# A change to a kernel

A Trainium2 kernel in raw Bass. Each change is traced through the code before it is run; then its result is given, and at the end why.

## The inputs

The reference program's inputs, by name, type and shape:

~~~text
x: float32 [8, 256, 128]
ctx_1024: float32 [8, 256, 128]
mask_B_ik0: int32 [8]
mask_BxS2_bk0: bool [8, 256]
L0_attn_q_w: float32 [128, 128]
L0_attn_k_w: float32 [128, 128]
L0_attn_v_w: float32 [128, 128]
L0_attn_o_w: float32 [128, 128]
L0_attn_q_b: float32 [128]
L0_attn_k_b: float32 [128]
L0_attn_v_b: float32 [128]
L0_attn_o_b: float32 [128]
L0_attn_ln_q_g: float32 [128]
L0_attn_ln_q_b: float32 [128]
L0_attn_ln_k_g: float32 [128]
L0_attn_ln_k_b: float32 [128]
L0_attn_ln_v_g: float32 [128]
L0_attn_ln_v_b: float32 [128]
L0_attn_beta_param: float32 [16]
L0_xattn_wq: float32 [128, 128]
L0_xattn_bq: float32 [128]
L0_xattn_wk: float32 [128, 128]
L0_xattn_bk: float32 [128]
L0_xattn_wv: float32 [128, 128]
L0_xattn_bv: float32 [128]
L0_xattn_wo: float32 [128, 128]
L0_xattn_bo: float32 [128]
L0_xattn_pos_bias: float32 [256, 256]
L0_xattn_gamma: float32 [128]
L0_xattn_beta: float32 [128]
L0_xattn_w1: float32 [128, 512]
L0_xattn_b1: float32 [512]
L0_xattn_w2: float32 [512, 128]
L0_xattn_b2: float32 [128]
L0_ffn_router_w: float32 [8, 128]
L0_ffn_rg: float32 [8, 128, 512]
L0_ffn_ru: float32 [8, 128, 512]
L0_ffn_rd: float32 [8, 512, 128]
L0_ffn_sg: float32 [128, 1024]
L0_ffn_su: float32 [128, 1024]
L0_ffn_sd: float32 [1024, 128]
L1_attn_q_w: float32 [128, 128]
L1_attn_k_w: float32 [128, 128]
L1_attn_v_w: float32 [128, 128]
L1_attn_conv_q_w: float32 [128, 4]
L1_attn_conv_k_w: float32 [128, 4]
L1_attn_conv_v_w: float32 [128, 4]
L1_attn_b_w: float32 [128, 8]
L1_attn_mix_w: float32 [128, 8]
L1_attn_mix_b: float32 [8]
L1_attn_mix_bias: float32 [8]
L1_attn_o_norm_w: float32 [16]
L1_attn_o_w: float32 [128, 128]
L1_xattn_w_q: float32 [1024, 128]
L1_xattn_b_q: float32 [1024]
L1_xattn_w_k: float32 [1024, 128]
L1_xattn_b_k: float32 [1024]
L1_xattn_w_v: float32 [1024, 128]
L1_xattn_b_v: float32 [1024]
L1_xattn_w_o: float32 [128, 1024]
L1_xattn_b_o: float32 [128]
L1_ffn_gate_w: float32 [8, 128]
L1_ffn_gate_b: float32 [8]
L1_ffn_w1: float32 [8, 128, 256]
L1_ffn_b1: float32 [8, 256]
L1_ffn_w2: float32 [8, 256, 128]
L1_ffn_b2: float32 [8, 128]
L2_attn_slope_rate: float32 [8, 1, 1]
L2_attn_qkvu_w: float32 [512, 128]
L2_attn_qkvu_b: float32 [512]
L2_attn_out_w: float32 [128, 128]
L2_attn_out_b: float32 [128]
L2_attn_theta: float32 [8, 1, 16]
L2_xattn_rms_scale: float32 [128]
L2_xattn_q_w: float32 [4, 128, 32]
L2_xattn_kv_w: float32 [2, 1, 128, 32]
L2_xattn_out_w: float32 [4, 32, 128]
L2_ffn_clip_x: float32 [1]
L2_ffn_clip_down: float32 [1]
L2_ffn_w_gate: float32 [352, 128]
L2_ffn_w_up: float32 [352, 128]
L2_ffn_w_down: float32 [128, 352]
L3_attn_Wq: float32 [128, 128]
L3_attn_bq: float32 [128]
L3_attn_Wk: float32 [128, 128]
L3_attn_bk: float32 [128]
L3_attn_Wv: float32 [128, 128]
L3_attn_bv: float32 [128]
L3_attn_Wo: float32 [128, 128]
L3_attn_bo: float32 [128]
L3_xattn_Wq: float32 [128, 128]
L3_xattn_bq: float32 [128]
L3_xattn_Wk: float32 [128, 128]
L3_xattn_bk: float32 [128]
L3_xattn_Wv: float32 [128, 128]
L3_xattn_bv: float32 [128]
L3_xattn_Wo: float32 [128, 128]
L3_xattn_bo: float32 [128]
L3_ffn_in_proj_w: float32 [384, 128]
L3_ffn_in_proj_b: float32 [384]
L3_ffn_out_proj_w: float32 [128, 128]
L3_ffn_out_proj_b: float32 [128]
L3_ffn_ln1_g: float32 [128]
L3_ffn_ln1_b: float32 [128]
L3_ffn_ln2_g: float32 [128]
L3_ffn_ln2_b: float32 [128]
L3_ffn_wg: float32 [128, 8]
L3_ffn_w1: float32 [8, 128, 512]
L3_ffn_b1: float32 [8, 512]
L3_ffn_w2: float32 [8, 512, 128]
L3_ffn_b2: float32 [8, 128]
~~~

## The kernel

This version passes the check below. Parts that the changes do not touch are left out, as marked.

~~~python
import numpy as np
import concourse.bass as bass
from concourse import mybir
F32 = mybir.dt.float32
BF16 = mybir.dt.bfloat16
I32 = mybir.dt.int32
U8 = mybir.dt.uint8
U32 = mybir.dt.uint32
ACT = mybir.ActivationFunctionType
ALU = mybir.AluOpType
AX = mybir.AxisListType
P = 128
B, S = 8, 256
N = B * S
CH = 512
NC = N // CH
# ... lines 17 to 20 left out
        self.sem = nc.alloc_semaphore(name)
        self.base = 0
    def at(self, n):
        return self.base + n
    def advance(self, n):
        self.base += n
class Chain:
    def __init__(self, eng, sem):
        self.eng, self.sem, self.n = eng, sem, 0
    def link(self, ins):
        self.n += 1
        ins.then_inc(self.sem, 1)
        self.eng.wait_ge(self.sem, self.n)
    def step(self, ins):
        self.n += 1
        ins.then_inc(self.sem, 1)
    def all_but(self, last):
        if self.n > last:
            self.eng.wait_ge(self.sem, self.n - last)
    def clear(self):
        if self.n:
            self.eng.wait_ge(self.sem, self.n)
            self.eng.sem_clear(self.sem)
            self.n = 0
class Core:
    SIGNALS = [
        "loaded", "loaded_ahead", "stored", "var_ready", "centred", "squared", "normed", "rooted", "inverted", "spread", "copied",
        "product_ready", "product_taken", "product_taken_v", "staged", "proj_ready", "proj_taken_v",
        "scores_ready", "scores_max", "probs_ready", "sums_inverted", "probs_picked", "probs_turned", "turned_copied", "turned_copied_s", "qk_ready", "qk_taken", "v_ready", "v_taken", "out_added",
        "mixed_ready", "mixed_taken", "out_turned", "out_copied", "out_product",
        "aux_pe", "aux_v", "aux_s", "aux_p", "aux_pe2", "aux_v2", "aux_s2", "aux_p2", "aux_pe3", "aux_v3", "aux_s3",
        "big_loaded", "rows_normed", "shift_spread", "shifts_ready", "weights_folded", "lengths_ready", "rows_copied",
        "banded_by_scalar", "banded_by_pool", "softened", "heads_picked", "heads_scaled", "zeros_made", "slots_cleared", "logits_ready", "tokens_turned", "tokens_copied", "power_ready",
        "route_centred", "route_exp", "experts_chosen", "counted", "slots_chosen", "slots_loaded", "slots_loaded_late",
        "slots_turned", "slots_copied", "gate_ready", "up_ready", "gate_done", "up_copied", "hidden_by_pool",
        "hidden_by_vector", "hidden_used", "shared_added", "rows_ready", "scales_ready",
        "gate_logits", "convolved", "permuted", "tokens_kept_s", "tokens_kept_v", "gates_shifted", "gates_ready",
        "keys_turned", "sizes_turned", "values_turned", "keys_kept", "pairs_by_pool", "sizes_kept", "keys_scaled", "coupled",
# ... lines 59 to 65 stand in the diff
        self.sig = {n: Signal(nc, n) for n in self.SIGNALS}
        self.dispatched = [Signal(nc, f"dispatched_{j}") for j in range(2)]
        self.rows_stored = [Signal(nc, f"rows_stored_{j}") for j in range(2)]
        self.gathered = [Signal(nc, f"gathered_{i}") for i in range(NC)]
        self.rest_ready = [Signal(nc, f"rest_ready_{z}") for z in range(2)]
        self.update_ready = [Signal(nc, f"update_ready_{z}") for z in range(2)]
        self.state_grown = [Signal(nc, f"state_grown_{z}") for z in range(2)]
        self.state_kept = [Signal(nc, f"state_kept_{z}") for z in range(2)]
        self.base_kept = [Signal(nc, f"base_kept_{z}") for z in range(2)]
        self.state_added = [Signal(nc, f"state_added_{z}") for z in range(2)]
        self.known_ready = [Signal(nc, f"known_ready_{z}") for z in range(2)]
        self.part_scaled = [Signal(nc, f"part_scaled_{z}") for z in range(2)]
        self.keep, self.shift = nc.alloc_sbuf_tensor("kept_values", [P, B], F32), nc.alloc_sbuf_tensor("mean_values", [P, B], F32)
        self.rates = nc.alloc_sbuf_tensor("decay_rates", [P, 8], F32)
        rows = E * int(1.25 * N / E)
# ... lines 81 to 85 left out
        self.psum = nc.alloc_psum_tensor("psum", [P, 8, CH], F32)
        self.X = nc.alloc_sbuf_tensor("residual", [P, N], F32)
        self.CT = nc.alloc_sbuf_tensor("context", [P, N], F32)
        self.HN = nc.alloc_sbuf_tensor("normed_input", [P, N], F32)
        self.T = nc.alloc_sbuf_tensor("tiles", [P, 4, N], F32)
# ... lines 91 to 98 left out
    def w(self, name):
        pack, off, shape = self.slots[name]
        t = self.small if pack == "small" else self.big
        n = int(np.prod(shape[1:]))
        off += self.pack_base[pack] if pack != "small" else 0
        return shaped(t[:, off:off + n], shape[1:])
# ... lines 105 to 114 left out
        self.core, self.off = core, 0
    def take(self, *dims):
        n = int(np.prod(dims))
        a = self.core.work[:, self.off:self.off + n]
        self.off += n
        assert self.off <= self.core.work_words, (self.off, self.core.work_words)
        return shaped(a, dims)
def start_loads(c, loads):
    nc = c.nc
    with nc.Block() as block:
        @block.sync
        def _(sp):
            for sig, dst, src in loads:
                sp.dma_start(dst, src).then_inc(sig.sem, 16)
    for sig, _, _ in loads:
        sig.advance(16)
def pack_load(c, sig, pack, lo=0, hi=None):
    words, at = c.packs[pack], c.pack_base[pack]
# ... lines 133 to 138 left out
        def _(sp):
            sp.wait_ge(sig.sem, sig.base)
def norm_stage(c, src, dst, eps, centre=True, gain=None, shift=None, times=None):
    nc = c.nc
    a = Arena(c)
    HF = CH // 2
    sq, std, inv, warm = a.take(N), a.take(2, HF), a.take(2, HF), a.take(1)
    avg, G = c.w("average"), P // NC
    ch = [slice(i * CH, (i + 1) * CH) for i in range(NC)]
# ... lines 148 to 150 left out
    spread = [6, 7, 0, 1, 2, 3, 4, 6]
    with nc.Block() as block:
        @block.tensor
        def _(pe):
# ... lines 155 to 170 left out
            for n in range(2 * NC):
# ... lines 172 to 177 left out
                nc.tensor.matmul(c.psum[:, spread[n], 0:HF], avg[group[n % 4], :], inv[group[n % 4], n // 4, :],
                                 start=True, stop=True, tile_position=(n % 4 * G, 0)).then_inc(c.spread.sem, 1)
        @block.vector
        def _(dve):
# ... lines 182 to 184 left out
            def scale(n):
# ... lines 186 to 203 left out
        def _(act):
# ... lines 205 to 230 left out
            if gain is not None:
                for i in range(NC):
                    act.wait_ge(c.normed.sem, c.normed.at(2 * i + 2))
                    nc.scalar.activation(dst[:, ch[i]], dst[:, ch[i]], ACT.Identity, scale=gain,
                                         bias=0.0 if shift is None else shift)
# ... lines 236 to 243 left out
def project_stage(c, jobs):
# ... lines 245 to 252 left out
    with nc.Block() as block:
# ... lines 254 to 266 left out
        def _(act):
            for n, (i, j) in enumerate(steps):
                if by_vector[n]:
                    continue
                _, _, bias, func, out, _ = jobs[j]
                act.wait_ge(c.product_ready.sem, c.product_ready.at(n + 1))
                nc.scalar.activation(out[:, i * CH:(i + 1) * CH], c.psum[:, n % 8, :], func or ACT.Identity,
                                     bias=0.0 if bias is None else bias).then_inc(c.product_taken.sem, 1)
        @block.vector
        def _(dve):
            for n, (i, j) in enumerate(steps):
                if not by_vector[n]:
                    continue
                _, _, bias, func, out, res = jobs[j]
# ... lines 281 to 287 left out
def attention_stage(c, H, dh, q_src, k_src, v_src, wq, bq, wk, bk, wv, bv, wo, bo, scale=1.0,
# ... lines 289 to 295 left out
    NG = H // 2
    vg = P // (2 * dh)
    vw = dh if shared_kv else P
    U = 4
    rows = 32 if dh < 32 else dh
# ... lines 301 to 316 left out
    turned = a.take(2, 2, 2, S)
# ... lines 318 to 324 left out
    ident = c.w("identity")
# ... lines 326 to 329 left out
    def scores(g):
        return pair(g).rearrange("p a (q k) -> p (a q) k", k=S)
# ... lines 332 to 335 left out
    mixed = None if still_values else c.psum[:, 6, 0:U * ve].rearrange("p (u d) -> p u d", d=ve)
# ... lines 337 to 363 left out
    def engine(eng, step, chain=None):
# ... lines 365 to 373 left out
    with nc.Block() as block:
# ... lines 375 to 400 left out
        def _(pe):
            def step(it, t, ok):
                g = t - 1
                if ok(g):
# ... lines 405 to 409 left out
                    for u in range(U):
# ... lines 411 to 416 left out
                        mm = nc.tensor.matmul(scores(g)[:, u, 0:seen(u)], lhs, rhs[:, 0:seen(u)], start=True, stop=True,
                                              tile_position=(base, 0))
# ... lines 419 to 515 left out
        def _(act):
            def step(it, t, ok):
# ... lines 518 to 524 left out
                if g < W and starts_tile(g):
                    i = g % NG // gpt
                    for n, (dst, b, src) in enumerate(((kb, bk, 6), (qb, bq, 7))):
                        act.wait_ge(c.qk_ready.sem, c.qk_ready.base + it * 2 * per["q"] + 2 * tile_n(g) + n + 1)
                        nc.scalar.activation(dst[:, tile_n(g) % 2, :], bank(src)[:, 0:S], ACT.Identity,
                                             bias=0.0 if b is None else b[:, i:i + 1]).then_inc(c.qk_taken.sem, 1)
# ... lines 531 to 555 left out
                elif ok(g):
# ... lines 557 to 559 left out
                    for u in range(U):
                        src = raw[:, g % 2, u, 0:seen(u)] if mask else scores(g)[:, u, :]
                        ins = nc.scalar.activation(probs[:, g % 2, u, 0:seen(u)], src, ACT.Exp,
                                                   bias=nbias[:, g % 2, u:u + 1], scale=scale,
# ... lines 564 to 685 left out
    _, values = banded_heads_buffers(c)
    with nc.Block() as block:
        @block.gpsimd
        def _(pool):
            nc.gpsimd.memset(zeros, 0.0).then_inc(c.zeros_made.sem, 1)
        @block.vector
        def _(dve):
            nc.vector.memset(values, 0.0).then_inc(c.aux_v.sem, 1)
            dve.wait_ge(c.aux_v.sem, c.aux_v.at(1))
            nc.vector.memset(values.rearrange("p b t h e -> p (b t h) e")[:, :, 8:9], 1.0)
        @block.sync
        def _(sp):
            sp.wait_ge(c.zeros_made.sem, c.zeros_made.at(1))
            sp.dma_start(c.slots_in.rearrange("(p r) x -> p (r x)", p=P), zeros).then_inc(c.slots_cleared.sem, 16)
# ... lines 700 to 703 left out
    top = c.work_words
# ... lines 705 to 723 left out
    inv = a.take(2, CH)
# ... lines 725 to 728 left out
    biases, rows = (bias_q, bias_k), (q, k)
    head_rows = c.w("L0a_head_rows")
    ident, ones, avg = c.w("identity"), c.w("ones"), c.w("average")
    wq, wk, wv, wo, bo = (c.w("L0a_" + s) for s in ("wq", "wk", "wv", "wo", "bo"))
    G = P // NC
    ch = [slice(i * CH, (i + 1) * CH) for i in range(NC)]
    band = [slice(i * 32, (i + 1) * 32) for i in range(4)]
# ... lines 736 to 841 left out
            def project(b):
                pe.wait_ge(c.out_copied.sem, c.out_copied.at(b + 1))
                nc.tensor.matmul(c.psum[:, 7, 0:S], wo, oT[:, b % 2, :], start=True, stop=True) \
                    .then_inc(c.out_product.sem, 1)
# ... lines 846 to 967 left out
        def _(dve):
            nc.vector.tensor_tensor(dst[:, lo], one[:, lo], other[:, lo], ALU.add)
        @block.gpsimd
        def _(pool):
            nc.gpsimd.tensor_tensor(dst[:, hi], one[:, hi], other[:, hi], ALU.add)
def sequence_pipeline(eng, step, depth, chain=None):
# ... lines 974 to 976 left out
    pairs = (B - first) // 2
# ... lines 978 to 1006 left out
    ident = c.w("identity")
# ... lines 1008 to 1060 left out
        def _(pool):
            def step(l, s, has):
                if has(0):
                    pool.wait_ge(c.aux_s2.sem, c.aux_s2.base + l + 1)
                    nc.gpsimd.tensor_tensor(ekv[:, s], ek[:, s], v[:, bass.ds(l * S, S)], ALU.mult) \
                        .then_inc(c.aux_p.sem, 1)
            sequence_pipeline(pool, step, 2)
# ... lines 1068 to 1107 left out
E = 8
NT = N // P
# ... lines 1110 to 1113 left out
def route_stage(c, src, router, bias, w_b, a, mode, capacity=None, w_t=None):
    nc = c.nc
    ident = c.w("identity")
    logits, p, t1, t2, first, second, weight, chosen = [a.take(NT, E) for _ in range(8)]
    before = a.take(NT, E)
# ... lines 1119 to 1123 left out
    def over(x):
        return x.unsqueeze(2).broadcast_to([P, NT, E])
# ... lines 1126 to 1143 left out
        def _(pool):
            if w_t is not None:
                nc.gpsimd.memset(w_t, 0.0)
            nc.gpsimd.memset(w_b[0], 0.0).then_inc(c.aux_p.sem, 1)
# ... lines 1148 to 1221 left out
def expert_stage(c, src, experts, w_b, a, out_bias=None, w_t=None):
# ... lines 1223 to 1353 left out
    ident = c.w("identity")
# ... lines 1355 to 1380 left out
    def over(x):
        return x.unsqueeze(2).broadcast_to([P, NT, E])
# ... lines 1383 to 1390 left out
        kind, e, _ = units[n]
# ... lines 1392 to 1722 left out
def delta_tokens(c, k, v, squares, kt, vt, gates, lengths, inv, sizes):
    nc = c.nc
    H = 8
# ... lines 1726 to 1747 left out
                    mm = nc.tensor.transpose(bank(n)[:, i, :], src[:, lo:lo + P], c.w("identity"))
# ... lines 1749 to 1785 left out
def delta_solve(c, kt, vt, sizes, sizes_r, k_r, X, tri, pair, own):
    nc = c.nc
    D, C = 16, 8
    NCH = P // C
    SHARE = 12
    ident = c.w("identity")
# ... lines 1792 to 1795 left out
    BY_POOL = (1, 2)
# ... lines 1797 to 1803 left out
    def product(eng, back, earlier):
        return eng.tensor_tensor(pair[back].rearrange("p (d n i) -> p d n i", d=D, n=NCH), keys[:, :, :, back:],
                                 earlier[:, :, :, 0:C - back], ALU.mult)
# ... lines 1807 to 1810 left out
        at = 0 if lo == 0 else 3 * CH
# ... lines 1812 to 1841 left out
        def _(act):
            for g in range(4):
                act.wait_ge(c.keys_turned.sem, c.keys_turned.at(g + 1))
                nc.scalar.copy(k_r[:, 4 * g:4 * g + 4, :], bank(1 + g)).then_inc(c.keys_kept.sem, 1)
# ... lines 1846 to 1906 left out
def delta_layouts(c, X, w_t, w_f, values, padded, masks):
    nc = c.nc
    D = 16
    ident = c.w("identity")
# ... lines 1911 to 1950 left out
        def _(act):
            for g in range(12):
                if by_scalar[g]:
                    act.wait_ge(c.columns_turned.sem, c.columns_turned.at(g + 1))
                    nc.scalar.copy(place(g), out_bank(g)).then_inc(c.columns_kept_s.sem, 1)
        @block.vector
        def _(dve):
            for g in range(12):
                if not by_scalar[g]:
                    dve.wait_ge(c.columns_turned.sem, c.columns_turned.at(g + 1))
                    nc.vector.tensor_copy(place(g), out_bank(g)).then_inc(c.columns_kept_v.sem, 1)
# ... lines 1962 to 1980 left out
    rows = c.w("L1a_rows")
    own_heads = c.w("L1a_own_heads").unsqueeze(1).broadcast_to([P, 4, P])
    band = [slice(32 * r, 32 * r + 32) for r in range(4)]
# ... lines 1984 to 2120 left out
def delta_outputs(c, k, q_odd, q_even, U, padded, masks, probs, oT, inv_q, gates, vt, o_t, squares, sums):
    nc = c.nc
    H, D = 8, 16
    ident = c.w("identity")
    band = [slice(32 * r, 32 * r + 32) for r in range(4)]
# ... lines 2126 to 2129 left out
    def scores(j):
        return c.psum[:, j, 0:3 * P].rearrange("p (a x) -> p a x", x=P)
# ... lines 2132 to 2135 left out
    def mixed(b):
        return c.psum[:, 4 + b % 2, 0:S]
    turned = c.psum[:, 6, 0:S].rearrange("p (t x) -> p t x", x=P)
# ... lines 2139 to 2258 left out
def delta_finish(c, o_t, sums, inv, o_f, weighted):
    nc = c.nc
    H, D = 8, 16
    ident, weight = c.w("identity"), c.w("L1a_onorm")
    blocks = o_f.rearrange("p (g j t r s) -> p g j t r s", j=4, t=2, r=4, s=32)
    inv4 = inv.rearrange("p (t b h) -> p t b h", t=2, b=B)
    bank = [c.psum[:, j, :].rearrange("p (g t r s) -> p g t r s", g=2, t=2, s=32) for j in range(4)]
# ... lines 2266 to 2272 left out
        for lo, at, count in moves(j):
# ... lines 2274 to 2277 left out
        def _(act):
            act.wait_ge(c.norms_summed.sem, c.norms_summed.base)
            nc.scalar.activation(sums, sums, ACT.Sqrt, scale=1.0 / D, bias=c.w("eps5")).then_inc(c.rooted.sem, 1)
            for n, j in enumerate((1, 3)):
                act.wait_ge(c.out_turned.sem, c.out_turned.at(j + 1))
                for dst, src in place(j):
                    nc.scalar.activation(dst, src, ACT.Identity, scale=weight)
# ... lines 2285 to 2305 left out
        def _(pool):
            pool.wait_ge(c.keep_ready.sem, c.keep_ready.at(1))
            for b in range(B):
                seq = slice(b * S, (b + 1) * S)
                nc.gpsimd.tensor_scalar(weighted[:, seq], c.CT[:, seq], c.keep[:, b:b + 1], c.shift[:, b:b + 1], ALU.mult,
                                        ALU.add)
        @block.tensor
        def _(pe):
            for j in range(4):
                pe.wait_ge(c.heads_scaled.sem, c.heads_scaled.at(2 * j + 2))
                for n in range(4):
                    mm = nc.tensor.transpose(c.psum[:, j, n * P:(n + 1) * P], o_t[:, n % 2, j + 4 * (n // 2), :], ident)
                mm.then_inc(c.out_turned.sem, 1)
    for s, n in ((c.rooted, 1), (c.heads_scaled, B), (c.out_turned, 4), (c.keep_ready, 1)):
        s.advance(n)
def layer1_attention(c):
    D = 16
# ... lines 2323 to 2333 left out
    k_r, X = words(2 * N, D, P), words(3 * N, 2 * D, P)
    U, padded = words(4 * N, NT, P), words(2 * N, 2 * N)
    tri, masks = words(5 * N, P // 8, 64), words(5 * N, 4, 3, P)
    at = 5 * N + 4 * 3 * P
    gates, lengths, inv = words(at, NT, 16), words(at + 256, 2 * P), words(at + 512, 2 * P)
    sizes, sizes_r = words(at + 768, 2, P), words(at + 1024, 2, P)
    at += 1280
    own = words(at, 1024)
    state, kept, base = words(at, 2, 4, P), words(at + 1024, 2, 2, 4 * P), words(at + 3072, 2, P)
# ... lines 2343 to 2367 left out
    wq, wk, wo = c.w("L1x_wq"), c.w("L1x_wk"), c.w("L1x_wo")
# ... lines 2369 to 2386 left out
    expert_stage(c, c.HN, experts, w_b, a, out_bias=c.w("L1f_b2"), w_t=w_t)
def rotary_projection(c, jobs, trig, scratch, decay, factor):
    nc = c.nc
    H, D = 8, 16
# ... lines 2391 to 2403 left out
        def _(pe):
            for n, (i, j) in enumerate(steps):
                src, w = jobs[j][0:2]
                if n >= 8:
                    pe.wait_ge(c.product_taken.sem, c.product_taken.at(n - 7))
                nc.tensor.matmul(c.psum[:, n % 8, :], w, src[:, i * CH:(i + 1) * CH], start=True, stop=True) \
                    .then_inc(c.product_ready.sem, 1)
# ... lines 2411 to 2454 left out
def layer2_attention(c):
    nc = c.nc
    H, D = 8, 16
# ... lines 2458 to 2477 left out
    ident = c.w("identity")
# ... lines 2479 to 2483 left out
    def grid(x):
        return x.rearrange("p (t k x) -> p t k x", t=2, k=2)
    made_values = c.psum[:, 4, 0:S].rearrange("p (k x) -> p k x", x=P)
    made_states, turned = grid(c.psum[:, 4, S:2 * S]), grid(c.psum[:, 5, :])
    scores = c.psum[:, 0:4, 0:S].rearrange("p r (k x) -> p r k x", x=P)
# ... lines 2489 to 2492 left out
        first, pairs = (0, 4) if t is None else (2 * t, 2)
        return bass.AP(tensor=flat.tensor, offset=flat.offset + first * 4 * D,
                       ap=[flat.ap[0], [4 * D, pairs], [3 * D, 2], [1, D]])
# ... lines 2496 to 2627 left out
        def _(dve):
            nc.vector.tensor_scalar(one_plus, one_plus, 1.0, None, ALU.add)
# ... lines 2630 to 2657 left out
        def _(pool):
            times(nc.gpsimd, q_swapped, "L2x_sin_q").then_inc(c.aux_p.sem, 1)
# ... lines 2660 to 2662 left out
    ident = c.w("identity")
# ... lines 2664 to 2667 left out
def layer2_mlp(c):
    nc = c.nc
    I = 352
    rows = [P, P, I - 2 * P]
# ... lines 2672 to 2677 left out
    ident = a.take(P // 2).bitcast(BF16)
# ... lines 2679 to 2688 left out
        def _(act):
            nc.scalar.activation(sigm, sigm, ACT.Sigmoid).then_inc(c.aux_s.sem, 1)
            nc.scalar.copy(ident, c.w("identity"))
        @block.gpsimd
        def _(pool):
            pool.wait_ge(c.aux_v.sem, c.aux_v.at(1))
            nc.gpsimd.partition_all_reduce(amax[:, 1:2], amax[:, 0:1], P, bass.bass_isa.ReduceOp.max) \
                .then_inc(c.aux_p.sem, 1)
# ... lines 2697 to 2734 left out
    turned = c.psum[:, 0:4, :].rearrange("p a x -> p (a x)").bitcast(BF16)
# ... lines 2736 to 2738 left out
        def _(pe):
            for i, r, m in order:
                mm = nc.tensor.transpose(turned[0:m, i * P:i * P + r], w_bf[0:r, i, 0:m], ident[0:r, 0:r])
            mm.then_inc(c.aux_pe.sem, 1)
        @block.vector
        def _(dve):
            dve.wait_ge(c.aux_pe.sem, c.aux_pe.at(1))
            for i, r, m in order:
                nc.vector.tensor_copy(w_t[0:m, i, 0:r], turned[0:m, i * P:i * P + r])
# ... lines 2748 to 2750 left out
    with nc.Block() as block:
# ... lines 2752 to 2761 left out
        def _(act):
            for n, (i, t) in enumerate(units):
                act.wait_ge(c.aux_pe.sem, c.aux_pe.at(n + 1))
                if n >= 2:
                    act.wait_ge(c.aux_v.sem, c.aux_v.at(n - 1))
                nc.scalar.activation(part[0:rows[t], n % 2, :], c.psum[0:rows[t], 2 * (n % 4), :], ACT.Silu,
                                     scale=ws[0:rows[t], t:t + 1]).then_inc(c.aux_s.sem, 1)
        @block.vector
        def _(dve):
            for n, (i, t) in enumerate(units):
                dve.wait_ge(c.aux_s.sem, c.aux_s.at(n + 1))
                nc.vector.scalar_tensor_tensor(hidden[t][0:rows[t], i * CH:(i + 1) * CH],
                                               c.psum[0:rows[t], 2 * (n % 4) + 1, :], ws[0:rows[t], 3 + t:4 + t],
                                               part[0:rows[t], n % 2, :], ALU.mult, ALU.mult) \
                    .then_inc(c.aux_v.sem, 1)
# ... lines 2777 to 2800 left out
        def _(pool):
            pool.wait_ge(c.aux_v.sem, c.aux_v.at(1))
            nc.gpsimd.partition_all_reduce(amax[:, 3:4], amax[:, 2:3], P, bass.bass_isa.ReduceOp.max) \
                .then_inc(c.aux_p.sem, 1)
# ... lines 2805 to 2808 left out
        def _(pe):
            for i in range(NC):
                for t in range(3):
                    mm = nc.tensor.matmul(c.psum[:, i, :], w_t[0:rows[t], 6 + t, :],
                                          hq[t][0:rows[t], i * CH:(i + 1) * CH], start=(t == 0), stop=(t == 2))
                mm.then_inc(c.aux_pe.sem, 1)
        @block.vector
        def _(dve):
            for i in range(NC):
                dve.wait_ge(c.aux_pe.sem, c.aux_pe.at(i + 1))
                x = c.X[:, i * CH:(i + 1) * CH]
                nc.vector.scalar_tensor_tensor(x, c.psum[:, i, :], ws[:, 7:8], x, ALU.mult, ALU.add)
    c.aux_pe.advance(NC)
def topk_attention(c):
    nc = c.nc
    H, D, K, U = 16, 8, 32, 4
    SCALE = float(D ** -0.5)
    NG, GROUPS, TILES = H // 2, B * H // 2, B * H // 4
# ... lines 2827 to 2829 left out
    turned = a.take(2, 2, 2, S)
    attended = a.take(2, 4, S)
    update = a.take(2, S)
# ... lines 2833 to 2835 left out
    ident = c.w("identity")
    wq, bq, wk, bk, wo = (c.w(f"L3a_{n}") for n in ("wq", "bq", "wk", "bk", "wo"))
    def bank(i):
        return c.psum[:, i, :]
    def scores(n):
        return c.psum[:, 2 * (n % 2):2 * (n % 2) + 2, :].rearrange("p a (q k) -> p (a q) k", k=S)
# ... lines 2842 to 2847 left out
    with nc.Block() as block:
        @block.tensor
        def _(pe):
            def project(tile):
# ... lines 2852 to 2859 left out
            def score(n):
# ... lines 2861 to 2879 left out
            def mix(n):
# ... lines 2881 to 2886 left out
                for kt in range(2):
                    for head in range(2):
                        at, lo = (n % 2 * 2 + head) * 32, (n % NG * 2 + head) * D
                        mm = nc.tensor.matmul(held(tile)[at:at + D, :], values[:, 2 * b + kt, lo:lo + D],
                                              turned[:, n % 2, head, kt, :], start=(kt == 0), stop=(kt == 1),
                                              tile_position=(0, at))
# ... lines 2893 to 2932 left out
        def _(act):
            ch = Chain(act, c.scalar_chain)
            def take_queries(tile):
# ... lines 2936 to 2939 left out
                nc.scalar.activation(qb[:, tile % 2, :], bank(7)[:, S:2 * S], ACT.Identity,
                                     bias=bq[:, tile % 4:tile % 4 + 1]).then_inc(c.qk_taken.sem, 1)
            def soften(n):
# ... lines 2943 to 2948 left out
                for u in range(U):
                    ins = nc.scalar.activation(few[:, s, u, :], top8[:, s, u].rearrange("p r x -> p (r x)"), ACT.Exp,
                                               bias=nbias[:, s, u:u + 1], scale=SCALE, accum_out=sums[:, s, u:u + 1])
                ins.then_inc(c.kept_summed.sem, 1)
                for u in range(U):
                    nc.scalar.activation(probs[:, s, u, :], scores(n)[:, u, :], ACT.Exp, bias=nbias[:, s, u:u + 1],
                                         scale=SCALE)
                    ins = nc.scalar.activation(rest[:, s, u, :], raw[:, s, u, :], ACT.Exp, bias=nbias[:, s, u:u + 1],
                                               scale=SCALE)
# ... lines 2958 to 2991 left out
        def _(dve):
# ... lines 2993 to 3006 left out
            def take_values(n):
                dve.wait_ge(c.v_ready.sem, c.v_ready.at(n + 1))
                dst = values[:, 4 * n:4 * n + 4, :]
# ... lines 3010 to 3034 left out
            last = GROUPS - 1
# ... lines 3036 to 3049 left out
            def add(b):
                pool.wait_ge(c.outputs_kept.sem, c.outputs_kept.at(b + 1))
                seq = sequence(b)
                g.tensor_tensor(c.X[:, seq], c.X[:, seq], update[:, b % 2, :], ALU.add).then_inc(c.out_added.sem, 1)
# ... lines 3054 to 3068 left out
def layer3_cross(c):
    nc = c.nc
    H, D = 16, 8
# ... lines 3072 to 3078 left out
    vb, probs, ex, turned = a.take(2, 2, P), a.take(2, 2, S), a.take(2, 2, S), a.take(2, S)
    m, r, inv = a.take(2, H), a.take(2, H), a.take(2, H)
    ident, kmask, vmask = c.w("identity"), c.w("L3x_kmask"), c.w("L3x_vmask")
    scale = float(D ** -0.5)
    def by_head(x):
        return x.rearrange("p (j h) -> p h j", h=H)
    def over(x):
        return x.unsqueeze(1).broadcast_to([P, J, H])
    def bank(s, t):
        return c.psum[:, 6 * s + t, 0:S]
    with nc.Block() as block:
        @block.gpsimd
        def _(pool):
            def step(l, s, has):
                if has(2):
                    pool.wait_ge(c.proj_ready.sem, c.proj_ready.base + l - 1)
                if has(0):
                    nc.gpsimd.tensor_copy(qb[:, s], q[:, bass.ds(l * S, S)])
                    nc.gpsimd.tensor_tensor(kb[:, s], k[:, bass.ds(l * S, S)], kmask, ALU.mult)
                    nc.gpsimd.tensor_copy(ctx_b[:, s], c.CT[:, bass.ds(l * S, S)]).then_inc(c.staged.sem, 1)
            sequence_pipeline(pool, step, 2)
        @block.tensor
        def _(pe):
            def step(l, s, has):
                if has(0):
                    pe.wait_ge(c.staged.sem, c.staged.base + l + 1)
                    if has(2):
                        pe.wait_ge(c.scores_max.sem, c.scores_max.base + 2 * l - 2)
                    for t in range(2):
                        nc.tensor.matmul(bank(s, t), qb[:, s, t * P:(t + 1) * P], kb[:, s], start=True, stop=True) \
                            .then_inc(c.scores_ready.sem, 1)
# ... lines 3110 to 3115 left out
                if has(1):
# ... lines 3117 to 3121 left out
                    mm.then_inc(c.probs_turned.sem, 1)
                    pe.wait_ge(c.turned_copied.sem, c.turned_copied.base + 2 * l)
                    if has(2):
                        pe.wait_ge(c.mixed_taken.sem, c.mixed_taken.base + l - 1)
# ... lines 3126 to 3128 left out
                    mm.then_inc(c.mixed_ready.sem, 1)
            sequence_pipeline(pe, step, 2)
        @block.scalar
        def _(act):
            def step(l, s, has):
                if has(0):
                    for t in range(2):
                        act.wait_ge(c.scores_max.sem, c.scores_max.base + 2 * l + t + 1)
                        nc.scalar.activation(ex[:, s, t, :], probs[:, s, t, :], ACT.Exp, scale=scale) \
                            .then_inc(c.probs_ready.sem, 1)
                if has(1):
                    act.wait_ge(c.probs_turned.sem, c.probs_turned.base + l)
                    if has(2):
                        act.wait_ge(c.mixed_ready.sem, c.mixed_ready.base + l - 1)
                    for kt in range(2):
                        nc.scalar.copy(turned[:, kt, :], c.psum[:, 3 + kt, 0:S]).then_inc(c.turned_copied.sem, 1)
                    act.wait_ge(c.mixed_ready.sem, c.mixed_ready.base + l)
                    nc.scalar.copy(q[:, bass.ds((l - 1) * S, S)], c.psum[:, 5, 0:S]).then_inc(c.mixed_taken.sem, 1)
            sequence_pipeline(act, step, 2)
        @block.vector
        def _(dve):
            chain = Chain(dve, c.vector_chain)
            v = nc.vector
            def step(l, s, has):
                if has(0):
                    if has(2):
                        dve.wait_ge(c.mixed_ready.sem, c.mixed_ready.base + l - 1)
                    for t in range(2):
                        dve.wait_ge(c.scores_ready.sem, c.scores_ready.base + 2 * l + t + 1)
                        chain.link(v.reduce_max(m[:, t, :], by_head(bank(s, t)), AX.X))
                        v.tensor_tensor(probs[:, s, t, :].rearrange("p (j h) -> p j h", h=H),
                                        bank(s, t).rearrange("p (j h) -> p j h", h=H), over(m[:, t, :]),
                                        ALU.subtract).then_inc(c.scores_max.sem, 1)
# ... lines 3162 to 3168 left out
                if has(1):
                    for t in range(2):
                        dve.wait_ge(c.probs_ready.sem, c.probs_ready.base + 2 * l - 1 + t)
                        chain.link(v.reduce_sum(r[:, t, :], by_head(ex[:, 1 - s, t, :]), AX.X))
                        chain.link(v.reciprocal(inv[:, t, :], r[:, t, :]))
                        v.tensor_tensor(probs[:, 1 - s, t, :].rearrange("p (j h) -> p j h", h=H),
                                        ex[:, 1 - s, t, :].rearrange("p (j h) -> p j h", h=H), over(inv[:, t, :]),
                                        ALU.mult).then_inc(c.probs_picked.sem, 1)
            sequence_pipeline(dve, step, 2, chain)
    c.v_taken.advance(B)
    for s, n in ((c.staged, 1), (c.scores_ready, 2), (c.scores_max, 2), (c.probs_ready, 2), (c.probs_picked, 2),
                 (c.proj_ready, 1), (c.probs_turned, 1), (c.turned_copied, 2), (c.mixed_ready, 1),
# ... lines 3181 to 3290 stand in the diff
    both = a.take(E, P)
    b_col, b_row = a.take(P), a.take(P)
    w1, w2, b1, b2 = c.w("L3f_w1"), c.w("L3f_w2"), c.w("L3f_b1"), c.w("L3f_b2")
    with nc.Block() as block:
        @block.tensor
        def _(pe):
            for e in range(E):
                for f in range(4):
                    mm = nc.tensor.matmul(c.psum[:, e // 4, (e % 4) * P:(e % 4 + 1) * P], w1[:, e, f, :],
                                          w2[:, e, f, :], start=(f == 0), stop=(f == 3))
            mm.then_inc(c.aux_pe.sem, 1)
# ... lines 3302 to 3305 left out
            mm.then_inc(c.aux_pe.sem, 1)
            pe.wait_ge(c.aux_v.sem, c.aux_v.at(2))
            nc.tensor.transpose(c.psum[:, 3, 0:P], b_col, c.w("identity")).then_inc(c.aux_pe.sem, 1)
        @block.scalar
        def _(act):
            act.wait_ge(c.aux_pe.sem, c.aux_pe.at(1))
            nc.scalar.copy(both, c.psum[:, 0:2, :].rearrange("p a (e x) -> p (a e) x", x=P))
        @block.vector
        def _(dve):
            nc.vector.memset(b_col, 0.0).then_inc(c.aux_v.sem, 1)
            dve.wait_ge(c.aux_v.sem, c.aux_v.at(1))
            dve.wait_ge(c.aux_pe.sem, c.aux_pe.at(2))
# ... lines 3318 to 3320 left out
            dve.wait_ge(c.aux_pe.sem, c.aux_pe.at(3))
# ... lines 3322 to 3330 left out
    with nc.Block() as block:
        @block.tensor
        def _(pe):
            def spread(n):
                i, e = units[n]
                if n >= 3:
                    pe.wait_ge(c.aux_v.sem, c.aux_v.at(n - 2))
                nc.tensor.matmul(c.psum[:, n % 3, :], pick[:, e, :], w_b[1][:, i * CH:(i + 1) * CH], start=True,
                                 stop=True).then_inc(c.aux_pe.sem, 1)
# ... lines 3340 to 3351 left out
        def _(dve):
            for n, (i, e) in enumerate(units):
                dve.wait_ge(c.aux_pe.sem, c.aux_pe.at(n + 1))
# ... lines 3355 to 3382 left out
def columns(v):
    return v.reshape(-1, P).T
# ... lines 3385 to 3403 left out
def lay_out(a):
    L = Layout()
# ... lines 3406 to 3413 left out
    rows = np.arange(P)[:, None]
# ... lines 3415 to 3456 left out
    nothing = np.zeros(8, np.float32)
# ... lines 3458 to 3471 left out
    after = np.arange(S)[None, :] > np.arange(S)[:, None]
# ... lines 3473 to 3487 left out
    w, bias = a["L2_attn_qkvu_w"].reshape(4, P, P), a["L2_attn_qkvu_b"].reshape(4, P)
# ... lines 3489 to 3524 left out
    L.add("L2", "L2f_clips", everywhere(np.concatenate([a["L2_ffn_clip_x"], a["L2_ffn_clip_down"]])))
    for s in "qk":
        L.add("L3", f"L3a_w{s}", padded_heads(a[f"L3_attn_W{s}"].T))
        L.add("L3", f"L3a_b{s}", padded_heads(a[f"L3_attn_b{s}"][None, :])[0].T)
    for sub, name in (("a", "attn"), ("x", "xattn")):
        L.add("L3", f"L3{sub}_wv", a[f"L3_{name}_Wv"].T)
        L.add("L3", f"L3{sub}_bv", everywhere(a[f"L3_{name}_bv"]))
        wo = a[f"L3_{name}_Wo"].T
        L.add("L3", f"L3{sub}_wo", padded_heads(wo.T).transpose(2, 1, 0) if sub == "a" else wo)
        L.add("L3", f"L3{sub}_bo", a[f"L3_{name}_bo"])
    for s in "qk":
        L.add("L3", f"L3x_w{s}", a[f"L3_xattn_W{s}"].T)
# ... lines 3537 to 3545 stand in the diff
        L.add("L3", f"L3f_g{n}", a[f"L3_ffn_ln{n}_g"])
        L.add("L3", f"L3f_h{n}", a[f"L3_ffn_ln{n}_b"])
    L.add("L3", "L3f_wg", a["L3_ffn_wg"])
    L.add("L3", "L3f_w1", a["L3_ffn_w1"].reshape(E, P, 4, P).transpose(3, 0, 2, 1))
    L.add("L3", "L3f_w2", a["L3_ffn_w2"].reshape(E, 4, P, P).transpose(2, 0, 1, 3))
    L.add("L3", "L3f_b1", a["L3_ffn_b1"].reshape(E, 4, P).transpose(2, 0, 1))
    L.add("L3", "L3f_b2", a["L3_ffn_b2"].T)
    return L
def decoder(nc, slots, packs, dram, x, ctx, out, upto=12):
# ... lines 3555 to 3568 left out
        def _(sp):
            sp.dma_start(out, c.X[:, :]).then_inc(c.stored.sem, 16)
            sp.wait_ge(c.stored.sem, c.stored.at(16))
# ... lines 3572 to 3577 left out
    L = lay_out(a)
# ... lines 3579 to 3591 left out
~~~

## The check

Each version is built for the chip and then run in the instruction-level simulator with its race detector on. The run must end, and the outputs must be finite and agree with the reference within bounds. A version can fail by a data race, a semaphore race, a deadlock, NaN or inf, wrong values, a read of memory that it has not written, or a refusal by the build. The simulator fills memory that was never written with NaN and refuses most reads of bytes that still belong to an earlier tile.

## Change 1, to the kernel above

~~~diff
--- before.py
+++ after.py
@@ -59,7 +59,7 @@
         "columns_turned", "columns_kept_s", "columns_kept_v", "queries_masked", "updates_moved", "updates_placed",
         "scores_masked", "gated", "norms_summed", "keep_ready",
         "kept_summed", "outputs_kept", "weighted", "rates_ready", "angles_ready", "tables_ready", "rotated", "states_made",
-        "states_scaled",
+        "states_scaled", "pairs_by_vector",
     ]
     def __init__(self, nc, slots, packs):
         self.nc, self.slots, self.packs = nc, slots, packs
@@ -3181,110 +3181,179 @@
                  (c.mixed_taken, 1)):
         s.advance(B * n)
     project_stage(c, [([q], [c.w("L3x_wo")], c.w("L3x_bo"), None, c.X, c.X)])
-def position_attention(c, q, k, v, out, scale):
+def position_attention(c, w, bias, wo, bo, scale):
     nc = c.nc
+    src = c.HN
+    BY_POOL = (2, 5)
+    BY_VECTOR = [l for l in range(B) if l not in BY_POOL]
+    ORDER = [0, 1, 3, 2, 4, 6, 5, 7]
+    q, k, v = (c.T[:, i, :] for i in range(3))
     a = Arena(c)
-    prod, less, ex = a.take(2, N), a.take(2, N), a.take(2, N)
-    weighted = a.take(N)
-    m, total, inv, mix = a.take(2, S), a.take(S), a.take(S), a.take(S)
-    def scores(s):
-        return c.psum[:, 4 * s:4 * s + 4, :].rearrange("p a x -> p (a x)")
+    pairs, pool_pairs = a.take(2, N), a.take(2, N)
+    spread_rows = a.take(B, P)
+    rows, rows_back = a.take(2, S), a.take(2, 2, P)
+    less, turned = a.take(2, B, 32), a.take(2, 2, P)
+    top, total, inv = a.take(2, 32), a.take(2, 32), a.take(2, 32)
+    weighted, folded = pairs, pool_pairs.rearrange("p a (b x) -> p a b x", b=2)[:, :, 0, :]
+    ident, heads, own = c.w("identity"), c.w("L3f_heads"), c.w("L3f_own")
+    k_banks = c.psum[:, 0:4, :].rearrange("p a x -> p (a x)")
+    scores, by_place, placed = c.psum[:, 4, :], c.psum[:, 5, :], c.psum[:, 6, :]
+    ch = [slice(i * CH, (i + 1) * CH) for i in range(NC)]
+    def pair_buffer(l):
+        if l in BY_POOL:
+            return pool_pairs[:, BY_POOL.index(l)]
+        return pairs[:, BY_VECTOR.index(l) % 2]
     def grid(x):
         return x.rearrange("p (m n) -> p m n", n=S)
-    def last(x):
-        return x.rearrange("p (m n) -> p n m", n=S)
-    def run(eng, step, chain=None):
-        step(0, 0, True, False)
-        if chain is not None:
-            chain.clear()
-        with eng.Fori(0, (B - 2) // 2) as i:
-            step(i * 2 + 1, 1, True, True)
-            step(i * 2 + 2, 0, True, True)
-            if chain is not None:
-                chain.clear()
-        step(B - 1, 1, False, True)
-        step(B, 0, False, True)
-        if chain is not None:
-            chain.clear()
-    is_last = lambda l: isinstance(l, int) and l == B
+    def over(l):
+        return q[:, l * S:(l + 1) * S].unsqueeze(1).broadcast_to([P, B, S])
+    def at_place(x, t):
+        return x.rearrange("p (t m x) -> p t m x", t=2, m=B)[:, t]
+    def banks(n):
+        return c.psum[:, 2 * (n % 3):2 * (n % 3) + 2, :]
+    def mixed(l):
+        return c.psum[:, 6 + l % 2, 0:S]
     with nc.Block() as block:
+        @block.tensor
+        def _(pe):
+            def project(n):
+                job, i = n // NC, n % NC
+                bank = i if job == 0 else 4 + i
+                if job == 2:
+                    pe.wait_ge(c.product_taken.sem, c.product_taken.at(n - NC + 1))
+                nc.tensor.matmul(c.psum[:, bank, :], w[:, job * P:(job + 1) * P], src[:, ch[i]], start=True, stop=True) \
+                    .then_inc(c.product_ready.sem, 1)
+            def score(n):
+                l = ORDER[n]
+                if n == 0:
+                    pe.wait_ge(c.product_taken.sem, c.product_taken.at(2 * NC + 1))
+                if l in BY_POOL:
+                    pe.wait_ge(c.pairs_by_pool.sem, c.pairs_by_pool.at(BY_POOL.index(l) + 1))
+                else:
+                    pe.wait_ge(c.pairs_by_vector.sem, c.pairs_by_vector.at(BY_VECTOR.index(l) + 1))
+                for j in range(4):
+                    mm = nc.tensor.matmul(scores[32 * j:32 * j + 32, :], heads[:, 28 - 4 * l:60 - 4 * l],
+                                          pair_buffer(l)[:, ch[j]], start=(n == 0), stop=(n == B - 1),
+                                          tile_position=(0, 32 * j))
+                mm.then_inc(c.scores_ready.sem, 1)
+            def spread(n):
+                l, jp = n // 2, n % 2
+                if n >= 3:
+                    pe.wait_ge(c.weighted.sem, c.weighted.at(n - 2))
+                for x in range(2):
+                    band = slice(32 * (2 * jp + x), 32 * (2 * jp + x) + 32)
+                    mm = nc.tensor.matmul(banks(n)[:, x, :], spread_rows[band, l, :], rows_back[band].rearrange("p m t x -> p (m t x)"),
+                                          start=True, stop=True, tile_position=(band.start, 0))
+                mm.then_inc(c.spread.sem, 1)
+            def mix(l):
+                pe.wait_ge(c.weights_folded.sem, c.weights_folded.at(l + 1))
+                if l >= 2:
+                    pe.wait_ge(c.mixed_taken.sem, c.mixed_taken.at(l - 1))
+                for i in range(4):
+                    mm = nc.tensor.matmul(mixed(l), wo, folded[:, l % 2, i * S:(i + 1) * S], start=(i == 0), stop=(i == 3))
+                mm.then_inc(c.mixed_ready.sem, 1)
+            for n in range(3 * NC):
+                project(n)
+            for n in range(B):
+                score(n)
+            for m in range(2):
+                pe.wait_ge(c.rows_copied.sem, c.rows_copied.at(m + 1))
+                for t in range(2):
+                    mm = nc.tensor.transpose(at_place(by_place, t).rearrange("p m x -> p (m x)")[:, m * P:(m + 1) * P],
+                                             rows[:, m, t * P:(t + 1) * P], ident)
+                mm.then_inc(c.tokens_turned.sem, 1)
+            for t in range(2):
+                pe.wait_ge(c.softened.sem, c.softened.at(t + 1))
+                for m in range(2):
+                    mm = nc.tensor.transpose(placed[:, (2 * m + t) * P:(2 * m + t + 1) * P], turned[:, t, m, :], ident)
+                mm.then_inc(c.probs_turned.sem, 1)
+            pe.wait_ge(c.turned_copied.sem, c.turned_copied.at(2))
+            for l in range(B):
+                spread(2 * l)
+                spread(2 * l + 1)
+                if l >= 2:
+                    mix(l - 2)
+            mix(B - 2)
+            mix(B - 1)
+        @block.scalar
+        def _(act):
+            for n in range(3 * NC):
+                job, i = n // NC, n % NC
+                act.wait_ge(c.product_ready.sem, c.product_ready.at(n + 1))
+                nc.scalar.activation((k, q, v)[job][:, ch[i]], c.psum[:, i if job == 0 else 4 + i, :], ACT.Identity,
+                                     bias=bias[:, job:job + 1]).then_inc(c.product_taken.sem, 1)
+            for l in range(B):
+                nc.scalar.activation(spread_rows[:, l, :], c.w("L3f_columns"), ACT.Copy, scale=own[:, l:l + 1])
+            act.wait_ge(c.scores_ready.sem, c.scores_ready.at(B))
+            for m in range(2):
+                nc.scalar.copy(rows[:, m, :], scores[:, m * S:(m + 1) * S]).then_inc(c.rows_copied.sem, 1)
+            for t in range(2):
+                act.wait_ge(c.scores_max.sem, c.scores_max.at(t + 1))
+                nc.scalar.activation(less[:, t], less[:, t], ACT.Exp, scale=scale).then_inc(c.probs_ready.sem, 1)
+            for t in range(2):
+                act.wait_ge(c.probs_turned.sem, c.probs_turned.at(t + 1))
+                nc.scalar.copy(rows_back[:, :, t, :], placed.rearrange("p (m t x) -> p m t x", m=2, t=2)[:, :, t, :]) \
+                    .then_inc(c.turned_copied.sem, 1)
         @block.gpsimd
         def _(pool):
-            def product(l, s):
-                nc.gpsimd.tensor_tensor(grid(prod[:, s]), grid(k),
-                                        q[:, bass.ds(l * S, S)].unsqueeze(1).broadcast_to([P, B, S]), ALU.mult) \
-                    .then_inc(c.aux_p.sem, 1)
-            def step(l, s, more, before):
-                if more:
-                    if before:
-                        pool.wait_ge(c.aux_pe.sem, c.aux_pe.base + l)
-                    product(l + 1, 1 - s)
-                if before:
-                    pool.wait_ge(c.aux_s.sem, c.aux_s.base + l)
-                    pool.wait_ge(c.aux_v2.sem, c.aux_v2.base + l)
-                    nc.gpsimd.tensor_tensor(weighted, ex[:, 1 - s], v, ALU.mult).then_inc(c.aux_p2.sem, 1)
-            product(0, 0)
-            run(pool, step)
-        @block.tensor
-        def _(pe):
-            def step(l, s, more, before):
-                if is_last(l):
-                    return
-                pe.wait_ge(c.aux_p.sem, c.aux_p.base + l + 1)
-                if before:
-                    pe.wait_ge(c.aux_v3.sem, c.aux_v3.base + l)
-                for i in range(NC):
-                    mm = nc.tensor.matmul(c.psum[:, 4 * s + i, :], c.w("L3f_heads"), prod[:, s, i * CH:(i + 1) * CH],
-                                          start=True, stop=True)
-                mm.then_inc(c.aux_pe.sem, 1)
-            run(pe, step)
-        @block.scalar
-        def _(act):
-            def step(l, s, more, before):
-                if is_last(l):
-                    return
-                act.wait_ge(c.aux_v3.sem, c.aux_v3.base + l + 2)
-                nc.scalar.activation(ex[:, s], less[:, s], ACT.Exp, scale=scale).then_inc(c.aux_s.sem, 1)
-            run(act, step)
+            for n, l in enumerate(BY_POOL):
+                pool.wait_ge(c.product_taken.sem, c.product_taken.at(NC + l // 2 + 1))
+                nc.gpsimd.tensor_tensor(grid(pool_pairs[:, n]), grid(k), over(l), ALU.mult).then_inc(c.pairs_by_pool.sem, 1)
+            for l in range(B):
+                pool.wait_ge(c.weighted.sem, c.weighted.at(2 * l + 2))
+                if l >= 2:
+                    pool.wait_ge(c.mixed_ready.sem, c.mixed_ready.at(l - 1))
+                wtd = weighted[:, l % 2].rearrange("p (b x) -> p b x", b=2)
+                nc.gpsimd.tensor_tensor(folded[:, l % 2], wtd[:, 0], wtd[:, 1], ALU.add).then_inc(c.weights_folded.sem, 1)
         @block.vector
         def _(dve):
             chain = Chain(dve, c.vector_chain)
-            nc.vector.memset(m[:, 0], 0.0).then_inc(c.aux_v3.sem, 1)
-            nc.vector.memset(m[:, 1], 0.0).then_inc(c.aux_v2.sem, 1)
-            dve.wait_ge(c.aux_v3.sem, c.aux_v3.base + 1)
-            dve.wait_ge(c.aux_v2.sem, c.aux_v2.base + 1)
-            def step(l, s, more, before):
-                if not is_last(l):
-                    dve.wait_ge(c.aux_pe.sem, c.aux_pe.base + l + 1)
-                    chain.link(nc.vector.reduce_max(m[:, s], last(scores(s)), AX.X))
-                    if before:
-                        dve.wait_ge(c.aux_s.sem, c.aux_s.base + l)
-                    nc.vector.tensor_tensor(grid(less[:, s]), grid(scores(s)),
-                                            m[:, s].unsqueeze(1).broadcast_to([P, B, S]),
-                                            ALU.subtract).then_inc(c.aux_v3.sem, 1)
-                if before:
-                    dve.wait_ge(c.aux_s.sem, c.aux_s.base + l)
-                    chain.link(nc.vector.reduce_sum(total, last(ex[:, 1 - s]), AX.X))
-                    chain.step(nc.vector.reciprocal(inv, total))
-                    dve.wait_ge(c.aux_p2.sem, c.aux_p2.base + l)
-                    nc.vector.reduce_sum(mix, last(weighted), AX.X).then_inc(c.aux_v2.sem, 1)
-                    dve.wait_ge(c.aux_v2.sem, c.aux_v2.base + l + 1)
-                    chain.all_but(0)
-                    chain.link(nc.vector.tensor_tensor(out[:, bass.ds((l - 1) * S, S)], mix, inv, ALU.mult))
-            run(dve, step, chain)
-    for s in (c.aux_pe, c.aux_p, c.aux_p2, c.aux_s):
-        s.advance(B)
-    for s in (c.aux_v2, c.aux_v3):
-        s.advance(B + 1)
+            vec = nc.vector
+            for n, l in enumerate(BY_VECTOR):
+                dve.wait_ge(c.product_taken.sem, c.product_taken.at(NC + l // 2 + 1))
+                if n >= 2:
+                    dve.wait_ge(c.scores_ready.sem, c.scores_ready.at(ORDER.index(BY_VECTOR[n - 2]) + 1))
+                vec.scalar_tensor_tensor(grid(pairs[:, n % 2]), grid(k_banks), bias[:, 0:1], over(l), ALU.add, ALU.mult) \
+                    .then_inc(c.pairs_by_vector.sem, 1)
+            dve.wait_ge(c.tokens_turned.sem, c.tokens_turned.at(2))
+            for t in range(2):
+                here = at_place(by_place, t)
+                chain.link(vec.reduce_max(top[:, t, :], here.rearrange("p m x -> p x m"), AX.X))
+                vec.tensor_tensor(less[:, t], here, top[:, t, :].unsqueeze(1).broadcast_to([P, B, 32]), ALU.subtract) \
+                    .then_inc(c.scores_max.sem, 1)
+            for t in range(2):
+                dve.wait_ge(c.probs_ready.sem, c.probs_ready.at(t + 1))
+                chain.link(vec.reduce_sum(total[:, t, :], less[:, t].rearrange("p m x -> p x m"), AX.X))
+                chain.link(vec.reciprocal(inv[:, t, :], total[:, t, :]))
+                vec.tensor_tensor(turned[:, t].rearrange("p m (j x) -> p (m j) x", x=32), less[:, t],
+                                  inv[:, t, :].unsqueeze(1).broadcast_to([P, B, 32]), ALU.mult).then_inc(c.softened.sem, 1)
+            def weigh(n):
+                l, jp = n // 2, n % 2
+                dve.wait_ge(c.spread.sem, c.spread.at(n + 1))
+                if l >= 2:
+                    dve.wait_ge(c.weights_folded.sem, c.weights_folded.at(l - 1))
+                vec.tensor_tensor(weighted[:, l % 2, jp * 2 * CH:(jp + 1) * 2 * CH], v[:, jp * 2 * CH:(jp + 1) * 2 * CH],
+                                  banks(n).rearrange("p a x -> p (a x)"), ALU.mult).then_inc(c.weighted.sem, 1)
+            def take(l):
+                dve.wait_ge(c.mixed_ready.sem, c.mixed_ready.at(l + 1))
+                x = src[:, l * S:(l + 1) * S]
+                vec.scalar_tensor_tensor(x, mixed(l), bo, x, ALU.add, ALU.add).then_inc(c.mixed_taken.sem, 1)
+            for n in range(2 * B):
+                weigh(n)
+                if n >= 6 and n % 2 == 0:
+                    take(n // 2 - 3)
+            for l in range(B - 3, B):
+                take(l)
+            chain.clear()
+    for s, n in ((c.product_ready, 3 * NC), (c.product_taken, 3 * NC), (c.pairs_by_pool, len(BY_POOL)),
+                 (c.pairs_by_vector, len(BY_VECTOR)), (c.scores_ready, B), (c.rows_copied, 2), (c.tokens_turned, 2),
+                 (c.scores_max, 2), (c.probs_ready, 2), (c.softened, 2), (c.probs_turned, 2), (c.turned_copied, 2),
+                 (c.spread, 2 * B), (c.weighted, 2 * B), (c.weights_folded, B), (c.mixed_ready, B), (c.mixed_taken, B)):
+        s.advance(n)
 def layer3_block(c):
     nc = c.nc
     norm_stage(c, c.X, c.HN, "eps5")
-    q, k, v, o = (c.T[:, i, :] for i in range(4))
-    w, bias = c.w("L3f_win"), c.w("L3f_bin")
-    project_stage(c, [([c.HN], [w[:, i * P:(i + 1) * P]], bias[:, i:i + 1], None, dst, None)
-                      for i, dst in enumerate((q, k, v))])
-    position_attention(c, q, k, v, o, float(32 ** -0.5))
-    project_stage(c, [([o], [c.w("L3f_wout")], c.w("L3f_bout"), None, c.HN, c.HN)])
+    position_attention(c, c.w("L3f_win"), c.w("L3f_bin"), c.w("L3f_wout"), c.w("L3f_bout"), float(32 ** -0.5))
     norm_stage(c, c.HN, c.HN, "eps5", gain=c.w("L3f_g1"), shift=c.w("L3f_h1"))
     a = Arena(c)
     w_t, w_b = a.take(N), parts_tile(a)
@@ -3537,9 +3606,12 @@
         L.add("L3", f"L3x_b{s}", a[f"L3_xattn_b{s}"])
     L.add("L3", "L3x_kmask", (np.arange(S)[None, :] % 16 == np.arange(P)[:, None] // 8).astype(np.float32))
     L.add("L3", "L3x_vmask", (np.arange(P)[:, None] % 16 == np.arange(P)[None, :] // 8).astype(np.float32))
-    L.add("L3", "L3f_win", a["L3_ffn_in_proj_w"].T)
-    L.add("L3", "L3f_bin", columns(a["L3_ffn_in_proj_b"]))
-    L.add("L3", "L3f_heads", (np.arange(P)[:, None] // 32 == np.arange(P)[None, :] // 32).astype(np.float32))
+    kqv = lambda x: np.concatenate([x[P:2 * P], x[0:P], x[2 * P:]])
+    L.add("L3", "L3f_win", kqv(a["L3_ffn_in_proj_w"]).T)
+    L.add("L3", "L3f_bin", columns(kqv(a["L3_ffn_in_proj_b"])))
+    L.add("L3", "L3f_heads", (np.arange(P)[:, None] // 32 == np.arange(60)[None, :] - 28).astype(np.float32))
+    L.add("L3", "L3f_columns", (np.arange(P)[:, None] % 4 == np.arange(P)[None, :] // 32).astype(np.float32))
+    L.add("L3", "L3f_own", (np.arange(P)[:, None] % 32 // 4 == np.arange(B)[None, :]).astype(np.float32))
     L.add("L3", "L3f_wout", a["L3_ffn_out_proj_w"].T)
     L.add("L3", "L3f_bout", a["L3_ffn_out_proj_b"])
     for n in "12":
~~~

### Trace

1. Hunks in order.
 - SIGNALS gains "pairs_by_vector".
 - `position_attention` is rewritten. Projections go through banks 0-3 (k) and 4-7 (q, then v). Scores use bank 4, `by_place` bank 5, `placed` bank 6, spreads bank pairs 0-1, 2-3, 4-5, and `mixed` banks 6 and 7. New arena tiles: pairs, pool_pairs, spread_rows, rows, rows_back, less, turned, top, total, inv.
 - `layer3_block` calls it on `c.HN` in place.
 - `lay_out` reorders win and bin to k, q, v, narrows `L3f_heads` to 60 columns, and adds `L3f_columns` and `L3f_own`.

2. Space and operands. The arena takes 8192 + 1024 + 512 + 512 + 512 + 512 + 192 = 11456 words, against 15616 before, so it fits. The weight pack grows by 60 - 128 + 128 + 8 = 68 words per partition; its total is in omitted lines. The fused DVE op has one PSUM tensor, `grid(k_banks)`, one SBUF tensor `over(l)` and a pointer scalar: legal. GpSimd sees only SBUF. `ACT.Copy, scale=own[:, l:l+1]` is a per-partition scale pointer, which ACTIVATE accepts; a builder rule specific to Copy is not shown.

3. Projections. n=0..3 write banks 0..3 and n=4..7 write banks 4..7. n=8 waits product_taken 8-4+1=5, which is q chunk 0 leaving bank 4; n=11 waits 8, bank 7. ACT uses the same bank formula and `(k, q, v)[job]` agrees with `kqv`. DVE and GpSimd wait 4 + l//2 + 1, so all of k plus q chunk l//2 are present. DVE's reads of banks 0-3 therefore come after ACT's reads of them.

4. Scores. BY_VECTOR is [0,1,3,4,6,7].
 - DVE n=2 (l=3) waits for scores_ready 1 (l=0), n=3 waits 2, n=4 waits 3, and n=5 (l=7) waits ORDER.index(4)+1=5. Each frees the buffer about to be rewritten.
 - PE takes vector pairs 1,2,3, pool 1, vector 4,5, pool 2, vector 6: no cycle.
 - `heads[:, 28-4l:60-4l]` puts head h in local column 4l+h. `start=(n == 0)` opens one group per quadrant of bank 4, after product_taken 9 has emptied it. Row 32j+4l+h then holds m=2j+b in half b.

5. First transpose. `rows[:, m, t*P:...]` lands at column m*128+32j+4l+h of half t in bank 5, so the grid index is 4b+j and x=4l+h; the maximum over eight entries is the softmax over all keys. Did v chunk 1 leave bank 5 first? The ACT copy that raises rows_copied follows the v activations in ACT's strict FIFO. DVE reads bank 5 only after `c.tokens_turned.at(2)`, hence after all four transposes: that bank has no writer beside its reader.

6. Softmax. reduce_max is linked before the subtract; exp waits scores_max t+1; the sum waits probs_ready t+1; sum and reciprocal are linked. `turned` receives (m j) = 4b+j, the inverse of step 5. Softened counts 1 and 2 meet PE's waits.

7. Second transpose, bank 6. PE code: `pe.wait_ge(c.softened.sem, c.softened.at(t + 1))`, two transposes into `placed[:, (2 * m + t) * P:...]`, then `mm.then_inc(c.probs_turned.sem, 1)`. ACT: `act.wait_ge(c.probs_turned.sem, c.probs_turned.at(t + 1))`, then a copy from `placed...[:, :, t, :]`.
 - For t=0 PE writes columns 0:128 and 256:384, and raises probs_turned to 1. ACT starts reading those columns in bank 6, over all 128 partitions.
 - For t=1 PE waits only for softened 2 and writes columns 128:256 and 384:512 of the same bank 6, on the same quadrants.
 Does softened 2 follow ACT's t=0 copy? DVE's t=1 work waits only for probs_ready 2, and ACT issued both exponentials before waiting on probs_turned 1. So no edge runs from that copy to the t=1 transposes; the only turned_copied wait, `c.turned_copied.at(2)`, comes after both. The bytes are disjoint. The Trainium skill's page on PSUM says that a TensorE write and a ScalarE read of one bank × quadrant collide even at disjoint columns, and must be ordered by bank. The access pair is unordered.

8. Can timing keep them apart? After softened 1, PE makes two transposes, then ACT copies 256 columns; meanwhile DVE makes a 256-element sum, a reciprocal and a 256-element product before softened 2. These spans are close, and no semaphore separates them. A detector that goes only by bytes, or by observed overlap, might stay silent.

9. Spread. Row 32j+4l+h is chosen by `own` and `columns`, so bank x gets m=2j+b, matching v's chunk order. n=0 uses banks 0-1, n=1 2-3, n=2 4-5; n=3 returns to 0-1 after weighted 1. n=15 waits weighted 13, whose n=12 used the same banks. Banks 4 and 5 had their last ACT and DVE reads before turned_copied 2. The two row tiles of one n go to different banks, and reuse by another row tile is held by the weighted wait.

10. Fold and mix. weigh for l=2 waits weights_folded 1, which frees pairs slot 0. Fold of l=2 waits mixed_ready 1, which frees its folded slot. mix(2) waits mixed_taken 1, raised by take(0) after weigh(6); spread(9), just before mix(2), needs weighted 7, which is reached. At the end, mix(5) waits 4 (take(3), at n=12), mix(6) waits 5, mix(7) waits 6: all reachable. mix(0)'s write of bank 6 follows turned_copied 2. Four accumulated chunks of the two-half fold cover eight keys. `take` adds the bias and the residual in place in HN after all projections.

11. Counts. Advances are product 12 and 12, pool 2, vector 6, scores 8, spread and weighted 16, folds and mixes 8, the rest 2; they equal the increments. `chain.clear()` ends DVE's work.

12. Weighing. Arithmetic, counts and slots agree. The one fault is step 7: ACT's read and PE's write of bank 6 with no ordering edge. It is possible on a schedule rather than certain to overlap, so some doubt remains, but a bank-level race check should report it before any result is compared. The forecast is a PSUM bank conflict in `placed`.

Verdict before the run: it fails with a data race (chance of passing: 42 in 100).

### Result

The version failed with a data race.

~~~text
PsumBankConflict: PSUM bank conflict (core 0): PE WRITE(psum) and the earlier Activation READ(psum) both use PSUM bank 6, partitions 0-31, and nothing orders them: the earlier instruction is Activation instruction #2491 and engine PE is only synchronized with Activation instructions through #2490.
Prior Instruction I-22458 : ACT TensorCopy wait:S[probs_turned]>=233 out=[dt.float32@work_set+9728:[[16896, 128], [256, 2], [1, 128]]] in=[dt.float32@psum_set+3072:[[4096, 128], [256, 2], [1, 128]]]  update:S[turned_copied]++1
Current Instruction I-22322 :  PE Matmult wait:S[softened]>=3 out=[dt.float32@psum_set+3200:[[4096, 128], [1, 128]]] in=[dt.float32@small_weights_set+389:[[1429, 128], [1, 128]], dt.float32@work_set+11008:[[16896, 128], [1, 128]]] start_tensor_calc=True stop_tensor_calc=True is_transpose=True tile_size=(128, 128) tile_position=(0, 0) 
~~~

## Trying a fix

Step 7 found this fault. Activation #2491, waiting for `probs_turned` 233, is the t=0 copy from bank 6. The PE transpose waiting for `softened` 3 is t=1, writing `psum_set+3200` there. PE is ordered only through #2490, so it needs `turned_copied` 1 first.

~~~diff
--- before.py
+++ after.py
@@ -3265,4 +3265,6 @@
             for t in range(2):
                 pe.wait_ge(c.softened.sem, c.softened.at(t + 1))
+                if t:
+                    pe.wait_ge(c.turned_copied.sem, c.turned_copied.at(t))
                 for m in range(2):
                     mm = nc.tensor.transpose(placed[:, (2 * m + t) * P:(2 * m + t + 1) * P], turned[:, t, m, :], ident)
~~~

PE's t=1 transposes now follow ACT's t=0 copy. That copy needs only `probs_turned` 1, already raised by then, so no cycle forms. The second `turned_copied` increment comes after the counted one on ACT, and its total stays 2. No space is added. The spread and `mixed` bank reuses recount as ordered; a later fault in values or omitted code, hidden by the early stop, is the remaining risk. Chance of passing: 88 in 100.

The patched version passed the check.

The pass confirms the edge: PE's t=1 transposes follow ACT's t=0 copy, whose end they must await while both halves use bank 6. It cures the fault, though no chip ran it, and gives up that overlap alone. Bank 7 for t=1 would also do. "That copy needs only `probs_turned` 1" is false: ACT first issues the t=1 exponential, which waits for `scores_max` 2. `softened` 2 already implies that.

## Why change 1 failed

The rule comes from the check's message and from the Trainium skill's page on PSUM: TensorE and ScalarE must be ordered by bank × quadrant, even at disjoint columns.

Before the change, `scores(s)` alternated between two sets of four banks. DVE was their only reader, and PE waited on `aux_v3` for the subtract of step l-2 before it wrote a set again. The rewrite added transposes that turn the weights back in two halves through one bank, bank 6, and it put no such wait before the second half.

A chip would be harmed wherever the two accesses overlap: the page records `PSUM_COLLISION` and wrong data for the reader. Whether they overlap in time was not measured.

The trace in hindsight. The verdict was right, though 42 in 100 left much doubt. Step 7 decided it and holds. Recounted: 11456 and 15616 arena words, 68 pack words, waits 5, 8 and 9, score waits 1, 2, 3 and 5, weighted waits 1, 7 and 13, and the mix waits all hold.

The result settles step 8's doubt: the checker goes by bank and needs an ordering edge, so disjoint bytes do not silence it. "These spans are close" was a guess. Step 2 left the weight pack total and the scale on `ACT.Copy` open; the patched version keeps both and passed.

To carry over. When a stage is split into halves that pass through PSUM, check whether the producer's second half writes the bank that another engine is still reading for the first half. Disjoint columns do not separate them; another bank, another quadrant or a wait on the reader does.
